# A change to a kernel

A Trainium2 kernel in raw Bass. Each change is traced through the code before it is run; then its result is given, and at the end why.

## The inputs

The reference program's inputs, by name, type and shape:

~~~text
x: float32 [6250, 512]
src: int32 [100000]
dst: int32 [100000]
L0_gnn_eps: float32 []
L0_gnn_W1: float32 [512, 1024]
L0_gnn_b1: float32 [1024]
L0_gnn_g1: float32 [1024]
L0_gnn_be1: float32 [1024]
L0_gnn_W2: float32 [1024, 512]
L0_gnn_b2: float32 [512]
L0_gnn_g2: float32 [512]
L0_gnn_be2: float32 [512]
L1_gnn_W: float32 [512, 512]
L1_gnn_b: float32 [512]
L1_gnn_gamma: float32 [512]
L1_gnn_beta: float32 [512]
~~~

## The kernel

This version passes the check below. Parts that the changes do not touch are left out, as marked.

~~~python
import concourse.bass as bass
from concourse import mybir
from contextlib import ExitStack
F32 = mybir.dt.float32
F32R = mybir.dt.float32r
BF16 = mybir.dt.bfloat16
I16 = mybir.dt.int16
I32 = mybir.dt.int32
ALU = mybir.AluOpType
ACT = mybir.ActivationFunctionType
AX = mybir.AxisListType
BN_EPS = 1e-05
LN_EPS = 1e-05
P = 128
class Shapes:
    def __init__(self, n, d, e, h):
# ... lines 17 to 19 left out
        self.PAIRS = self.TILES // 2
        self.W = 2 * self.NT
# ... lines 22 to 28 left out
        assert self.CHUNKS % self.STRIDE == 0 and e % P
# ... lines 30 to 32 left out
        assert self.CHUNKS % self.SLOTS[0] == 0
        self.SPLIT = (8, 2)
# ... lines 35 to 40 left out
    def split_places(self, layer):
        return [2 * k + 1 for k in range(self.SPLIT[layer])]
# ... lines 43 to 62 left out
class Setup:
    def __init__(self, nc, z, m, sem, at, room):
        self.nc, self.z, self.m = nc, z, m
        T, R = z.TILES, z.ROW_BLOCKS
# ... lines 67 to 69 left out
        def sb(name, shape, dt=F32, size=4):
# ... lines 71 to 74 left out
            assert at - top <= room
# ... lines 76 to 91 left out
        self.first = sb("first", [1, T + 2])
# ... lines 93 to 104 left out
        self.src_ps = [m.bank(2)[:, 0:half], m.bank(3)[:, 0:P * R - half]]
        self.dst_ps = [m.bank(4)[:, 0:half], m.bank(5)[:, 0:P * R - half]]
        self.row_ps = m.bank(0)[0:1, 0:T + 2]
        self.falls_ps, self.shift_ps = m.bank(1)[0:1, 0:1], m.bank(1)[:, 1:2]
        self.first_ps, self.weight_ps = m.bank(7)[0:T, 126:127], m.bank(7)[0:T, 127:128]
        self.vecs_ps = m.bank(7)[:, 0:m.VECS]
# ... lines 111 to 133 left out
    def sync(self, sp):
        z, m = self.z, self.m
        R = z.ROW_BLOCKS
# ... lines 137 to 145 left out
        for out, edges, after, landed in ((self.dst_rows, m.dst_d, 0, self.dst_in), (self.src_rows, m.src_d, 0, self.src_in),
                                          (self.next_rows, m.dst_d, 1, self.next_in)):
# ... lines 148 to 157 left out
    def scalar(self, act):
# ... lines 159 to 168 left out
        nc.scalar.activation(m.vecs[:], self.vecs_ps, ACT.Copy).then_inc(self.vecs_done, 1)
        act.wait_ge(self.vecs_done, 1)
    def gpsimd(self, pool):
        nc, z, m = self.nc, self.z, self.m
        T, R = z.TILES, z.ROW_BLOCKS
# ... lines 174 to 191 left out
        nc.gpsimd.sem_inc(self.waited, 1)
    def tensor(self, pe):
        nc, z, m = self.nc, self.z, self.m
        T, R = z.TILES, z.ROW_BLOCKS
# ... lines 196 to 202 left out
        for b in range(R):
            last = turn(self.dst_ps, self.dst_f, b)
        last.then_inc(self.dst_turned, 1)
        pe.wait_ge(self.compared, 1)
        for b in range(R):
            last = nc.tensor.matmul(self.row_ps, m.ones[:, 0:1], self.is_before[:, b, :], start=b == 0, stop=b == R - 1)
        last.then_inc(self.row_counted, 1)
        pe.wait_ge(self.src_made, 1)
        for b in range(1, R):
            last = turn(self.src_ps, self.src_f, b)
        last.then_inc(self.src_turned, 1)
# ... lines 214 to 224 left out
        for n, (a, b) in enumerate(((0, self.need_cut), (self.need_cut, z.CHUNKS))):
            last = nc.tensor.matmul(m.bank(4 + n)[0:1, 0:b - a], self.weight_column[:], self.at_least[:, a:b],
                                    start=True, stop=True)
        last.then_inc(self.need_summed, 1)
# ... lines 229 to 231 left out
    def vector(self, dve):
        nc, z, m = self.nc, self.z, self.m
        T, R = z.TILES, z.ROW_BLOCKS
# ... lines 235 to 239 left out
        first, flags = self.first, self.flags
# ... lines 241 to 250 left out
        nc.vector.sem_inc(self.dst_made, 1)
# ... lines 252 to 262 left out
        link(nc.vector.tensor_tensor(self.over[:], self.row_ps[:, 2:T + 2], first[:, 1:T + 1], ALU.subtract))
        nc.vector.tensor_tensor(self.weight[:], first[:, 0:T], first[:, 1:T + 1], ALU.subtract)
# ... lines 265 to 275 left out
        for out, base, more in ((m.groups, 1.0, z.ALL_GROUPS - 1.0), (m.rounds, 1.0, z.PAIRS - 1.0),
# ... lines 277 to 288 left out
        nc.vector.sem_inc(self.src_done, 1)
# ... lines 290 to 296 left out
        for n, (a, b) in enumerate(((0, self.need_cut), (self.need_cut, z.CHUNKS))):
            link(nc.vector.scalar_tensor_tensor(self.need[:, a:b], m.bank(4 + n)[0:1, 0:b - a], 2.0 - z.WINDOW,
                                                self.index[0:1, a:b], ALU.add, ALU.add))
        link(nc.vector.tensor_tensor(self.need_all[:], self.need_all[:], self.need[:], ALU.subtract))
        link(nc.vector.scalar_tensor_tensor(self.need[:], self.need_all[:], flags[:, 1:2], self.need[:], ALU.mult,
                                            ALU.add))
        for S, table in zip(z.SLOTS, m.need):
# ... lines 304 to 314 left out
        nc.vector.sem_inc(self.control_ready, 1)
def gather_phase(nc, z, m, layer):
    KM = z.KH if layer == 0 else z.KD
    OWN_PARTS = 16 * len(sprayed(z.NT))
    SPLIT = z.SPLIT[layer]
    WINDOW = z.WINDOW
    SPLIT_AT, ORDER = z.split_places(layer), z.order(layer)
    WHOLE_AT = [p for p in range(WINDOW) if p not in SPLIT_AT]
    HALVES = KM // 2
    USES = z.PAIRS * z.ALL_GROUPS
    S = z.SLOTS[layer]
# ... lines 326 to 330 left out
    assert PART <= CUT and ORDER[-1] in WHOLE_AT
# ... lines 332 to 338 left out
    with ExitStack() as ctx:
# ... lines 340 to 342 left out
        if layer == 0:
# ... lines 344 to 346 left out
            assert CUT <= z.W2_SLOTS
        else:
            ring = m.ring
        rows_hi, rows_lo = sb("rows_hi", [P, SPLIT, z.D], F32R), sb("rows_lo", [P, SPLIT, z.D], F32R)
        select = [sb(f"select{h}", [P, WINDOW - SPLIT, z.NT]) for h in range(2)]
        select_r = [sb(f"select_r{h}", [P, SPLIT, z.NT], F32R) for h in range(2)]
        local = [sb(f"local{h}", [P, WINDOW]) for h in range(2)]
        own = [sb(f"own{h}", [z.NT, z.D]) for h in range(2)]
        sums = [sb(f"sums{h}", [z.NT, z.D]) for h in range(2)]
        sumsT_hi = sb("sumsT_hi", [P, z.KD, z.W], F32R)
        sumsT_lo = sb("sumsT_lo", [P, z.KD, z.W], F32R)
        staged = m.staged[layer]
        if layer == 0:
            hidden = m.hidden
        else:
            edge_count = [sb(f"edge_count{h}", [P, 2, z.NT], BF16) for h in range(2)]
            lone = [sb(f"lone{h}", [z.NT, 1]) for h in range(2)]
        gathered = [sem(f"gathered{s}") for s in range(S)]
        landed = sem("landed")
        staged_in = two("staged_in")
        used = sem("used")
        local_done = two("local_done")
        select_done = two("select_done")
        split_hi = sem("split_hi")
        split_lo = sem("split_lo")
        split_used = sem("split_used")
        own_in = two("own_in")
        sums_done = two("sums_done")
        agg_zeroed = sem("agg_zeroed")
        counts_zeroed = sem("counts_zeroed")
        turned = sem("turned")
        hi_done = sem("hi_done")
        lo_done = sem("lo_done")
        product_done = sem("product_done")
        product_out = sem("product_out")
        out_done = sem("out_done")
        stats_done = sem("stats_done")
        last_stats = sem("last_stats")
        counted = two("counted")
        waited = sem("waited")
        ended = sem("ended")
        lone_done = sem("lone_done")
        weights_in = sem("weight_in")
        weights_hi = sem("weights_hi")
        weights_lo = sem("weights_lo")
        weight_turned = sem("weight_turned")
        w3_ps = m.banks(2, 2 + z.KD)
# ... lines 394 to 401 stand in the diff
            return blocks.rearrange("p k n -> p (k n)")
        def slot(s):
            return ring[:, s * z.D:(s + 1) * z.D]
        def within(engine, value, most, why):
            return nc.s_assert_within(engine.snap(value), 0, most, skip_runtime_bounds_check_because=why)
        def of_use(engine, i, groups, g):
            return within(engine, i * groups + g, USES - 1, "i and g count below the pairs and the groups")
        def first_chunk(engine, tile, g):
            first = engine.value_load(m.first[:, bass.ds(tile, 1)], min_val=0, max_val=z.CHUNKS - WINDOW)
            return within(engine, first + g * z.STRIDE, z.CHUNKS - WINDOW + 1, "first is 0 unless there is but one group")
        def of_chunk(engine, first, place):
            at = within(engine, (first + place) % S * z.D, (S - 1) * z.D, "a slot of the ring")
            return ring[:, bass.ds(at, z.D)]
        def tile_done(v, h):
            return 2 * PER_TILE * v + USED_START + PER_TILE * (h + 1)
        def tile_done_before(v, h):
            return 2 * PER_TILE * v + USED_START + PER_TILE * (h - 1)
        with nc.Block(name=f"gather{layer}") as block:
            @block.sync
            def _(sp):
                if layer == 0:
                    setup.sync(sp)
                    sp.wait_ge(setup.control_ready, 1)
                rounds = sp.value_load(m.rounds, min_val=1, max_val=z.PAIRS)
                def land(r, b, a, e):
                    for s in range(a, e):
                        sp.wait_ge(gathered[s], 16 * (r * (BLOCKS + (s < PART)) + b) + 16)
                        nc.sync.sem_inc(landed, 1)
                def stage(part, b):
                    a, e = STAGED[part]
                    sp.dma_start(staged[:, a:e], m.src_tab[:, bass.ds(b * S + a, e - a)]).then_inc(staged_in[part], 16)
                with sp.Fori(0, rounds) as r:
                    with sp.Fori(0, BLOCKS) as b:
                        for part in range(2):
                            land(r, b, *STAGED[part])
                            stage(part, b + 1)
                    if PART:
                        land(r, BLOCKS, 0, PART)
                        sp.wait_ge(staged_in[1], sp.snap(16 * STAGINGS * r + 16 * BLOCKS))
                        for part in range(2):
                            stage(part, 0)
                for part in range(2):
                    sp.wait_ge(staged_in[part], sp.snap(16 * STAGINGS * rounds))
                    nc.sync.sem_inc(ended, 1)
                if layer == 1:
                    groups = sp.value_load(m.groups, min_val=1, max_val=z.ALL_GROUPS)
                    sp.wait_ge(used, tile_done(groups * z.PAIRS - 1, 1))
                    nc.sync.sem_inc(ended, 1)
                    for b in range(2):
                        for out, from_ in m.loads_ahead(1, b):
                            sp.dma_start(out, from_).then_inc(m.own_ahead[1][b], 16)
            @block.gpsimd
            def _(pool):
                def gather(s):
                    nc.gpsimd.indirect_dma_start(
                        slot(s), None, table, bass.IndirectOffsetOnAxis(ap=staged[:, s:s + 1], axis=0)
                    ).then_inc(gathered[s], 16)
                def slots_of_block(r, b, most):
                    for part, (from_, to) in enumerate(STAGED):
                        if from_ >= most:
                            break
                        pool.wait_ge(staged_in[part], 16 * STAGINGS * r + 16 * b)
                        nc.gpsimd.sem_inc(waited, 1)
                        for a in range(from_, min(to, most), z.BLOCK):
                            e = min(a + z.BLOCK, to, most)
                            end = pool.value_load(m.need[layer][:, bass.ds(b * ENDS + a // z.BLOCK, 1)], min_val=0,
                                                  max_val=2 * WINDOW * z.ALL_GROUPS)
                            pool.wait_ge(used, (end + 1) // 2 + USED_START + r * (PER_TILE * 2 * z.ALL_GROUPS))
                            nc.gpsimd.sem_inc(waited, 1)
                            for s in range(a, e):
                                gather(s)
                if layer == 0:
                    setup.gpsimd(pool)
                for s in range(CUT):
                    gather(s)
                if layer == 0:
                    pool.wait_ge(setup.table_out, 16)
                    pool.wait_ge(setup.vecs_done, 1)
                    pool.wait_ge(setup.control_ready, 1)
                    nc.gpsimd.sem_inc(waited, 1)
                for s in range(CUT, S):
                    gather(s)
                rounds = pool.value_load(m.rounds, min_val=1, max_val=z.PAIRS)
                begin = pool.alloc_register(f"pool_begin{layer}")
                pool.reg_mov(begin, 1)
                with pool.Fori(0, rounds) as r:
                    with pool.Fori(pool.snap(begin, min_val=0, max_val=1), BLOCKS) as b:
                        slots_of_block(r, b, S)
                    if PART:
                        slots_of_block(r, BLOCKS, PART)
                    pool.reg_mov(begin, 0)
            @block.vector
            def _(dve):
# ... lines 495 to 500 stand in the diff
                dve.reg_mov(before, 0)
                nc.vector.memset(m.bank(1), 0.0).then_inc(agg_zeroed, 1)
                nc.vector.memset(own[1][:], 0.0).then_inc(own_in[1], OWN_PARTS)
                nc.vector.memset(sums[0][:], 0.0).then_inc(sums_done[0], 1)
                dve.wait_ge(agg_zeroed, 1)
                def low_weight(n, from_, hi, lo):
                    dve.wait_ge(weights_hi, n)
                    nc.vector.tensor_tensor(flat(lo), from_, flat(hi).bitcast(F32), ALU.subtract
                                            ).then_inc(weights_lo, 1)
                def selection(v, h, tile, first):
                    dve.wait_ge(used, tile_done_before(v, h))
                    base = m.tile_bases[:, bass.ds(tile + 1, 1)]
                    nc.vector.tensor_scalar(local[h][:, 0:WINDOW - 1], m.dst_t[:, bass.ds(first, WINDOW - 1)], base, None,
                                            ALU.subtract).then_inc(local_done[h], 1)
                    nc.vector.tensor_scalar(local[h][:, WINDOW - 1:], m.dst_t[:, bass.ds(first + (WINDOW - 1), 1)], base,
                                            m.shift[:, 0:1], ALU.subtract, ALU.add).then_inc(local_done[h], 1)
                    dve.wait_ge(local_done[h], 2 * v + 2)
                    split_local = local[h][:, 1:2 * SPLIT + 1].rearrange("p (k two) -> p k two", two=2)[:, :, 0:1]
                    nc.vector.tensor_tensor(select_r[h][:], m.column_ps[:, None, :].broadcast_to([P, SPLIT, z.NT]),
                                            split_local.broadcast_to([P, SPLIT, z.NT]), ALU.is_equal
                                            ).then_inc(select_done[h], 1)
                    whole_local = local[h][:, 0:2 * SPLIT].rearrange("p (k two) -> p k two", two=2)[:, :, 0:1]
                    nc.vector.tensor_tensor(select[h][:, 0:SPLIT, :], m.column_ps[:, None, :].broadcast_to([P, SPLIT, z.NT]),
                                            whole_local.broadcast_to([P, SPLIT, z.NT]), ALU.is_equal)
                    rest = WINDOW - 2 * SPLIT
                    nc.vector.tensor_tensor(select[h][:, SPLIT:, :], m.column_ps[:, None, :].broadcast_to([P, rest, z.NT]),
                                            local[h][:, 2 * SPLIT:, None].broadcast_to([P, rest, z.NT]), ALU.is_equal
                                            ).then_inc(select_done[h], 1)
                    if layer == 1:
                        dve.wait_ge(select_done[h], 2 * v + 2)
                        with nc.allow_low_precision(reason="counts up to WINDOW are exact in bfloat16"):
                            nc.vector.tensor_reduce(edge_count[h][:, 0, :],
                                                    select_r[h][:].bitcast(F32).rearrange("p k n -> p n k"),
                                                    AX.X, ALU.add)
                            nc.vector.tensor_reduce(edge_count[h][:, 1, :], select[h][:].rearrange("p k n -> p n k"),
                                                    AX.X, ALU.add).then_inc(counted[h], 1)
# ... lines 537 to 544 stand in the diff
                    dve.wait_ge(turned, reads + (2 if h == 0 else 1))
                    if layer == 0:
                        weight = m.self_weight[0:z.NT, :]
                    else:
                        nc.vector.tensor_scalar(lone[h][:], count_ps[0:z.NT, bass.ds(tile, 1)], 0.0, None,
                                                ALU.is_equal).then_inc(lone_done, 1)
                        dve.wait_ge(lone_done, 2 * reads + (2 if h == 0 else 1))
                        weight = lone[h][:]
                    nc.vector.scalar_tensor_tensor(sums[h][:], own[h][:], weight, m.bank(h)[0:z.NT, :], ALU.mult,
                                                   ALU.add).then_inc(sums_done[h], 1)
                def low_part(job):
                    dve.wait_ge(product_done, HALVES * job + 1)
                    for b in range(2):
                        dve.wait_ge(hi_done, 2 * job + b + 1)
                        half = slice(b * z.KD // 2, (b + 1) * z.KD // 2)
                        nc.vector.tensor_tensor(
                            sumsT_lo[:, half, :], turn_ps[:, b, 0:z.W * z.KD // 2].rearrange("p (k n) -> p k n", n=z.W),
                            sumsT_hi[:, half, :].bitcast(F32), ALU.subtract).then_inc(lo_done, 1)
                def statistics(job, pair, a, b):
                    for k in range(a, b):
                        dve.wait_ge(out_done, KM * job + k + 1)
                        from_ = hidden[:, k, :] if layer == 0 else m.h3T[:, k, bass.ds(pair * z.W, z.W)]
                        last = nc.vector.bn_stats(stats[:, k, bass.ds(pair * 6, 6)], from_)
                    return last
                if layer == 1:
                    nc.vector.tensor_copy(m.column_ps, m.column[:, 0:z.NT]).then_inc(agg_zeroed, 1)
                    dve.wait_ge(agg_zeroed, 2)
                    low_weight(1, flat(w3_ps), m.w3_hi[:], m.w3_lo[:])
                selection(0, 0, 0, first_chunk(dve, 0, 0))
                if layer == 0:
                    dve.wait_ge(weights_hi, 1)
                    for n in range(W_PARTS):
                        at = slice(n * z.D, (n + 1) * z.D)
                        nc.vector.tensor_tensor(flat(m.w1_lo[:])[:, at], m.weight_in[:, at],
                                                flat(m.w1_hi[:])[:, at].bitcast(F32), ALU.subtract).then_inc(weights_lo, 1)
                else:
                    dve.wait_ge(counts_zeroed, 1)
                with dve.Fori(0, z.PAIRS) as i:
                    with dve.Fori(0, groups) as g:
                        v = of_use(dve, i, groups, g)
                        pair = dve.snap(before, min_val=0, max_val=z.PAIRS - 1)
                        first = [first_chunk(dve, tiles(i, h), g) for h in range(2)]
                        read_sums(v, tiles(pair, 1), 1)
                        low_rows(v, 0, first[0], 0, 2)
                        low_part(v)
                        low_rows(v, 0, first[0], 2, 5)
                        selection(v, 1, tiles(i, 1), first[1])
                        low_rows(v, 0, first[0], 5, SPLIT)
                        read_sums(v, tiles(i, 0), 0)
                        low_rows(v, 1, first[1], 0, 4)
                        next_pair = within(dve, (v + 1) // groups, z.PAIRS, "v counts below pairs times groups")
                        selection(v + 1, 0, tiles(next_pair, 0),
                                  first_chunk(dve, tiles(next_pair, 0), dve.snap((v + 1) % groups)))
                        low_rows(v, 1, first[1], 4, 6)
                        statistics(v, pair, 0, KM // 2)
                        low_rows(v, 1, first[1], 6, SPLIT)
                        statistics(v, pair, KM // 2, KM).then_inc(stats_done, 1)
                        dve.reg_mov(before, i)
                uses = dve.snap(groups * z.PAIRS)
                read_sums(uses, tiles(z.PAIRS - 1, 1), 1)
                low_part(uses)
                if layer == 0:
                    low_weight(2, m.weight_in[:], m.w2_hi[:], m.w2_lo[:])
                for k in range(KM):
                    statistics(uses, z.PAIRS - 1, k, k + 1).then_inc(last_stats, 1)
                    if k:
                        dve.wait_ge(last_stats, k)
                        nc.vector.bn_aggr(bn_tmp[:, k - 1, 0:2], stats[:, k - 1, :])
                dve.wait_ge(last_stats, KM)
                nc.vector.bn_aggr(bn_tmp[:, KM - 1, 0:2], stats[:, KM - 1, :])
            @block.tensor
            def _(pe):
                nc.tensor.sem_inc(used, USED_START)
                nc.tensor.sem_inc(split_used, SPLIT)
                nc.tensor.sem_inc(turned, 1)
                nc.tensor.sem_inc(product_done, 1)
                if layer == 0:
                    setup.tensor(pe)
                groups = pe.value_load(m.groups, min_val=1, max_val=z.ALL_GROUPS)
                per_pair = pe.value_load(m.per_pair, min_val=0, max_val=z.CHUNKS)
                last_place = pe.value_load(m.last_place, min_val=WINDOW - 2, max_val=WINDOW - 1)
                def agg(h):
                    return m.bank(h)[0:z.NT, :]
                def clear(i, h):
                    pe.wait_ge(sums_done[h], i * groups + 1)
                    nc.tensor.matmul(agg(h)[:, 0:1], m.zeros[:, 0:z.NT], m.ones[:, 0:1],
                                     start=True, stop=False, skip_group_check=True)
                def scatter(i, v, g, tile, h):
                    tile_use = pe.snap(2 * v + h)
                    first = first_chunk(pe, tile, g)
                    begin = pe.snap(i * per_pair + first + 1)
                    pe.wait_ge(sums_done[h], v + 1)
                    pe.wait_ge(select_done[h], 2 * v + 2)
# ... lines 638 to 644 stand in the diff
                                high.then_inc(used, 1)
                            nc.tensor.matmul(agg(h), select_r[h][:, k, :], rows_lo[:, k, :], start=False,
                                             stop=False, skip_group_check=True).then_inc(split_used, 1)
                        else:
                            if n + 1 == WINDOW and layer == 1:
                                pe.wait_ge(counted[h], v + 1)
                                for c in range(2):
                                    nc.tensor.matmul(count_ps[0:z.NT, bass.ds(tile, 1)], edge_count[h][:, c, :],
                                                     m.ones[:, 0:1], start=False, stop=c == 1, skip_group_check=True)
                            place = last_place if p + 1 == WINDOW else p
                            pe.wait_ge(landed, begin + place)
                            whole = nc.tensor.matmul(agg(h), select[h][:, WHOLE_AT.index(p), :], of_chunk(pe, first, place),
                                                     start=False, stop=n + 1 == WINDOW, skip_group_check=True)
                            if n % 2:
                                whole.then_inc(used, 1)
                        if n + 1 in PRODUCT_AT[h]:
                            product(v, PRODUCT_AT[h][n + 1])
                def turn(job):
                    pe.wait_ge(lo_done, 2 * job + 1)
                    for h in range(2):
                        pe.wait_ge(sums_done[h], job + 1)
                    for k in range(z.KD):
                        for h in range(2):
                            at = (k % (z.KD // 2)) * z.W + h * z.NT
# ... lines 669 to 681 stand in the diff
                            last = nc.tensor.matmul(out, w[:, k, o * P:(o + 1) * P], s[:, k, :], start=n == 0,
                                                    stop=n == len(parts) - 1)
                    last.then_inc(product_done, 1)
                if layer == 1:
                    pe.wait_ge(weights_in, 16 * z.KD)
                    for k in range(z.KD):
                        for o in range(z.KD):
                            last = nc.tensor.transpose(m.bank(2 + k)[:, o * P:(o + 1) * P],
                                                       w3_in[:, o * z.D + k * P:o * z.D + (k + 1) * P], m.ident[:])
                    last.then_inc(weight_turned, 1)
                    pe.wait_ge(weights_lo, 1)
                    nc.tensor.matmul(count_ps[0:z.NT, 0:z.TILES], m.zeros[:, 0:z.NT], m.ones[:],
                                     start=True, stop=False, skip_group_check=True).then_inc(counts_zeroed, 1)
                with pe.Fori(0, z.PAIRS) as i:
                    clear(i, 0)
                    clear(i, 1)
                    with pe.Fori(0, groups) as g:
                        v = of_use(pe, i, groups, g)
                        turn(v)
                        scatter(i, v, g, tiles(i, 0), 0)
                        scatter(i, v, g, tiles(i, 1), 1)
# ... lines 703 to 712 stand in the diff
                    act.wait_ge(setup.weight_in, 16 * z.KD)
                    nc.scalar.activation(flat(m.w1_hi[:]), m.weight_in[:], ACT.Copy).then_inc(weights_hi, 1)
                    act.wait_ge(setup.control_ready, 1)
                groups = act.value_load(m.groups, min_val=1, max_val=z.ALL_GROUPS)
                per_pair = act.value_load(m.per_pair, min_val=0, max_val=z.CHUNKS)
                before = act.alloc_register(f"act_before{layer}")
                act.reg_mov(before, 0)
                def load_own(v, tile, h):
                    act.wait_ge(sums_done[h], v + 1)
                    for a, b in sprayed(z.NT):
                        act.dma_start(own[h][a:b, :], table[bass.ds(tile * z.NT + a, b - a), :]).then_inc(own_in[h], 16)
                def high_part(job):
                    act.wait_ge(turned, job + 2)
                    act.wait_ge(product_done, HALVES * job + 1)
                    for b in range(2):
                        nc.scalar.activation(
                            sumsT_hi[:, b * z.KD // 2:(b + 1) * z.KD // 2, :],
                            turn_ps[:, b, 0:z.W * z.KD // 2].rearrange("p (k n) -> p k n", n=z.W),
                            ACT.Copy).then_inc(hi_done, 1)
# ... lines 732 to 747 stand in the diff
                        else:
                            nc.scalar.activation(m.h3T[:, o, bass.ds(pair * z.W, z.W)], from_, ACT.Relu,
# ... lines 750 to 756 stand in the diff
                    act.wait_ge(weights_lo, W_PARTS)
                    for k in range(z.KH):
                        act.dma_start(m.weight_in[:, k * z.D:(k + 1) * z.D], m.w2_d[k * P:(k + 1) * P, :]
                                      ).then_inc(weights_in, 16)
                else:
                    for k in range(z.KD):
                        act.dma_start(w3_in[:, k * z.D:(k + 1) * z.D], m.w3_d[k * P:(k + 1) * P, :]
                                      ).then_inc(weights_in, 16)
                    act.wait_ge(weight_turned, 1)
                    nc.scalar.activation(flat(m.w3_hi[:]), flat(w3_ps), ACT.Copy).then_inc(weights_hi, 1)
                with act.Fori(0, z.PAIRS) as i:
                    with act.Fori(0, groups) as g:
                        v = of_use(act, i, groups, g)
                        pair = act.snap(before, min_val=0, max_val=z.PAIRS - 1)
                        first = [first_chunk(act, tiles(i, h), g) for h in range(2)]
                        high_rows(i, v, 0, first[0], 0, 2)
                        high_part(v)
                        load_own(v, tiles(i, 0), 0)
                        load_own(v, tiles(i, 1), 1)
                        high_rows(i, v, 0, first[0], 2, 6)
                        read_product(v, pair, 0)
                        high_rows(i, v, 0, first[0], 6, SPLIT)
                        high_rows(i, v, 1, first[1], 0, 2)
                        read_product(v, pair, 1)
                        if layer == 0:
                            high_rows(i, v, 1, first[1], 2, 5)
                            read_product(v, pair, 2)
                            high_rows(i, v, 1, first[1], 5, SPLIT)
                            read_product(v, pair, 3)
                        act.reg_mov(before, i)
                uses = act.snap(groups * z.PAIRS)
                if layer == 0:
                    act.wait_ge(weights_in, 16 * z.KH)
                    act.wait_ge(used, tile_done(uses - 1, 0))
# ... lines 791 to 797 stand in the diff
        dve.wait_ge(act_sem, 1)
        nc.vector.reciprocal(scale[:], tmp[:, :, 2]).then_inc(dve_sem, 1)
        dve.wait_ge(dve_sem, 2)
        nc.vector.tensor_tensor(scale[:], scale[:], gamma, ALU.mult).then_inc(dve_sem, 1)
        dve.wait_ge(dve_sem, 3)
        nc.vector.tensor_tensor(bias[:], tmp[:, :, 0], scale[:], ALU.mult).then_inc(dve_sem, 1)
        dve.wait_ge(dve_sem, 4)
        nc.vector.tensor_tensor(bias[:], beta, bias[:], ALU.subtract).then_inc(dve_sem, 1)
    if act is not None:
        act.wait_ge(dve_sem, 1)
        nc.scalar.activation(tmp[:, :, 2], tmp[:, :, 1], ACT.Sqrt, bias=m.bn_eps[:, 0:1]).then_inc(act_sem, 1)
        act.wait_ge(dve_sem, 5)
def hidden_phase(nc, z, m):
    KK = z.KH // 2
    UNITS = 1 + z.PAIRS // 2
    assert z.PAIRS % 4 == 1 and z.KD == 4
    with ExitStack() as ctx:
        sb = lambda name, shape, dt=F32: ctx.enter_context(nc.sbuf_tensor(name, shape, dt))
        sem = PhaseSemaphores(nc, ctx, "hidden")
        two = lambda name: [sem(f"{name}{f}") for f in range(2)]
        act_f = [sb(f"act_f{f}", [P, 2, KK, z.W]) for f in range(2)]
        act_hi = [sb(f"act_hi{f}", [P, 2, KK, z.W], F32R) for f in range(2)]
        act_lo = [sb(f"act_lo{f}", [P, 2, KK, z.W], F32R) for f in range(2)]
        scale, bias = sb("scale1", [P, z.KH]), sb("bias1", [P, z.KH])
        loaded = two("loaded")
        rectified = two("rectified")
        hi_done = two("hi_done")
        lo_done = two("lo_done")
        used = sem("used")
        product_done = sem("product_done")
        out_done = sem("out_done")
        product_out = two("product_out")
        stats_done = sem("stats_done")
        bn_dve, bn_act = sem("bn_dve"), sem("bn_act")
        def out_ps(b, o, pairs):
            return m.bank(4 * b + o)[:, 0:pairs * z.W]
        def columns(u):
            return bass.ds((2 * u - 2) * z.W, 2 * z.W)
        last_columns = slice((z.PAIRS - 1) * z.W, z.PAIRS * z.W)
        with nc.Block(name="hidden") as block:
            @block.sync
            def _(sp):
                def load(u, f):
                    sp.dma_start(act_f[f][:].rearrange("p a k n -> p a (k n)"),
                                 m.hidden_d[bass.ds((2 * u - 2) * P, 2 * P), f * KK * z.W:(f + 1) * KK * z.W]
# ... lines 843 to 847 left out
                for b in range(2):
                    for out, from_ in m.loads_ahead(0, b):
                        sp.dma_start(out, from_).then_inc(m.own_ahead[0][b], 16)
# ... lines 851 to 855 left out
            def _(act):
                nc.scalar.sem_inc(product_out[0], 1)
                nc.scalar.sem_inc(product_out[1], 1)
                batch_norm_constants(nc, z, m, bn_dve, bn_act, None, act, m.g1, m.be1, scale, bias, z.KH, m.bn_tmp1)
                def rectify(u, f):
                    act.wait_ge(loaded[f], 16 * u)
                    for k in range(KK):
                        last = nc.scalar.activation(act_f[f][:, :, k, :], act_f[f][:, :, k, :], ACT.Relu,
                                                    scale=scale[:, f * KK + k:f * KK + k + 1],
                                                    bias=bias[:, f * KK + k:f * KK + k + 1])
                    last.then_inc(rectified[f], 1)
                def high_part(u, f):
# ... lines 868 to 872 left out
                    nc.scalar.activation(act_hi[f][:], act_f[f][:], ACT.Copy).then_inc(hi_done[f], 1)
                def first(f):
                    for k in range(KK):
                        last = nc.scalar.activation(m.hidden[:, f * KK + k, :], m.hidden[:, f * KK + k, :], ACT.Relu,
                                                    scale=scale[:, f * KK + k:f * KK + k + 1],
                                                    bias=bias[:, f * KK + k:f * KK + k + 1])
                    last.then_inc(rectified[f], 1)
                    act.wait_ge(rectified[f], 1)
                    nc.scalar.activation(act_hi[f][:, 0, :, :], m.hidden[:, f * KK:(f + 1) * KK, :], ACT.Copy
                                         ).then_inc(hi_done[f], 1)
                def read_out(u, b, pairs, to):
# ... lines 884 to 888 left out
                    nc.scalar.sem_inc(product_out[b], 1)
# ... lines 890 to 905 left out
            def _(dve):
                batch_norm_constants(nc, z, m, bn_dve, bn_act, dve, None, m.g1, m.be1, scale, bias, z.KH, m.bn_tmp1)
                def low_part(u, f):
                    dve.wait_ge(hi_done[f], u + 1)
                    nc.vector.tensor_tensor(act_lo[f][:], act_f[f][:], act_hi[f][:].bitcast(F32), ALU.subtract
                                            ).then_inc(lo_done[f], 1)
                def first(f):
                    dve.wait_ge(hi_done[f], 1)
                    nc.vector.tensor_tensor(act_lo[f][:, 0, :, :], m.hidden[:, f * KK:(f + 1) * KK, :],
                                            act_hi[f][:, 0, :, :].bitcast(F32), ALU.subtract).then_inc(lo_done[f], 1)
                def statistics(u, o):
                    dve.wait_ge(out_done, z.KD * u + o + 1)
                    for a in range(2):
                        pair = 2 * u - 2 + a
                        last = nc.vector.bn_stats(m.stats2[:, o, bass.ds(pair * 6, 6)],
                                                  m.h2T[:, o, bass.ds(pair * z.W, z.W)])
                    return last
# ... lines 923 to 925 left out
                for o in range(z.KD):
                    dve.wait_ge(out_done, o + 1)
                    nc.vector.bn_stats(m.stats2[:, o, (z.PAIRS - 1) * 6:], m.h2T[:, o, last_columns])
# ... lines 929 to 942 left out
            def _(pe):
                def half(u, b, f, pairs):
                    pe.wait_ge(lo_done[f], u + 1)
                    for o in range(z.KD):
# ... lines 947 to 949 left out
                        for k in range(KK):
                            for part, (w, s) in enumerate(((m.w2_hi, act_hi[f]), (m.w2_hi, act_lo[f]), (m.w2_lo, act_hi[f]))):
                                last = nc.tensor.matmul(
# ... lines 953 to 955 left out
                        if f == 1:
                            last.then_inc(product_done, 1)
                    return last
                def unit(u, b, n, pairs):
                    pe.wait_ge(product_out[b], n + 1)
# ... lines 961 to 966 left out
def rows_phase(nc, z, m, layer):
# ... lines 968 to 971 left out
    U = z.STEP_TILES
    STEPS = z.TILES // U
    SW = U * z.NT
    PARTS = 16 * len(sprayed(z.NT))
    BANKS = 8
    N_ACT = U - 2
    LAST = STEPS - 1
    assert STEPS >= 4 and z.D % 2 == 0
    with ExitStack() as ctx:
# ... lines 981 to 992 left out
        both = [sb(f"both{b}", [z.NT, U]) for b in range(2)]
# ... lines 994 to 1016 left out
        with nc.Block(name=f"rows{layer}") as block:
            @block.sync
            def _(sp):
# ... lines 1020 to 1022 left out
                def store(i, tiles):
# ... lines 1024 to 1026 left out
                for i in range(STEPS):
# ... lines 1028 to 1030 left out
                    if 1 <= i:
                        sp.wait_ge(norm_act, N_ACT * i)
                        sp.wait_ge(norm_pool, i)
                        store(i - 1, slice(0, U))
                sp.wait_ge(norm_dve, 1)
                store(LAST, slice(0, U - 2))
                sp.wait_ge(norm_act, N_ACT * LAST + 1)
                sp.wait_ge(norm_pool, LAST + 1)
                store(LAST, slice(U - 2, U))
# ... lines 1040 to 1042 left out
            def _(act):
                batch_norm_constants(nc, z, m, bn_dve, bn_act, None, act, gamma, beta, scale, bias, z.KD, tmp)
                def features(i, tiles=slice(0, U)):
                    from_ = featT[:, :, i * SW:(i + 1) * SW].rearrange("p k (n u) -> p k u n", u=U)
                    for k in range(z.KD):
                        last = nc.scalar.activation(normed[i % 2][:, k, tiles, :], from_[:, k, tiles, :],
                                                    ACT.Relu if layer == 0 else ACT.Identity,
                                                    scale=scale[:, k:k + 1], bias=bias[:, k:k + 1])
                    last.then_inc(normed_done, 1)
# ... lines 1052 to 1076 left out
            def _(pool):
# ... lines 1078 to 1082 left out
                def moments(i):
# ... lines 1084 to 1087 left out
                    nc.gpsimd.sem_inc(waited, 1)
                    nc.gpsimd.tensor_tensor(both[b][:], six[b][:, :, 1], six[b][:, :, 4], ALU.add)
                    link(nc.gpsimd.tensor_tensor(apart[:], six[b][:, :, 1], six[b][:, :, 4], ALU.subtract))
# ... lines 1091 to 1094 left out
                def norms(i, tiles):
# ... lines 1096 to 1098 left out
                    nc.gpsimd.sem_inc(waited, 1)
                    for u in tiles:
                        last = nc.gpsimd.tensor_scalar(done[i % 2][:, u, :], y[i % 3][:, u, :], inverse[i % 2][:, u:u + 1],
                                                       offset[i % 2][:, u:u + 1], ALU.mult, ALU.add)
                    last.then_inc(norm_pool, 1)
# ... lines 1104 to 1108 left out
            def _(pe):
                for i in range(STEPS):
                    for u in range(U):
# ... lines 1112 to 1115 left out
                        for k in range(z.KD):
                            last = nc.tensor.transpose(m.bank(n % BANKS)[0:z.NT, k * P:(k + 1) * P],
                                                       normed[i % 2][:, k, u, :], m.ident[:])
                        last.then_inc(turned, 1)
            @block.vector
            def _(dve):
# ... lines 1122 to 1136 left out
                def sums(i, u):
                    n = i * U + u
                    dve.wait_ge(turned, n + 1)
                    nc.vector.scalar_tensor_tensor(y[i % 3][:, u, :], own[i % 2][:, u, :], times,
                                                   m.bank(n % BANKS)[0:z.NT, 0:z.D], ALU.mult, ALU.add).then_inc(y_done, 1)
# ... lines 1142 to 1144 left out
                def mean_variance(i, u):
                    dve.wait_ge(six_done, i * U + u + 1)
                    last = nc.vector.bn_aggr(mean_var[:, u, :], six[i % 2][:, u, :])
                    if u == U - 1:
                        last.then_inc(aggr_done, 1)
# ... lines 1150 to 1171 left out
                for u in range(U - 2):
                    last = nc.vector.tensor_scalar(done[LAST % 2][:, u, :], y[LAST % 3][:, u, :],
                                                   inverse[LAST % 2][:, u:u + 1], offset[LAST % 2][:, u:u + 1],
                                                   ALU.mult, ALU.add)
                last.then_inc(norm_dve, 1)
class Memory:
    pass
def gnn_kernel(nc, x, src, dst, eps, w1, b1, g1, be1, w2, b2, g2, be2, w3, b3, g3, be3, out):
# ... lines 1180 to 1184 left out
    m.hidden_d = nc.dram_tensor("hidden_d", (z.PAIRS * P, z.KH * z.W), F32, kind="Internal").ap()
    m.x1_d = nc.dram_tensor("x1_d", (z.N, z.D), F32, kind="Internal").ap()
    with ExitStack() as ctx:
        def sb(name, shape, dt=F32, side="left", scope=ctx):
            return scope.enter_context(nc.sbuf_tensor(name, shape, dt, side=side))
        psum = ctx.enter_context(nc.psum_tensor("psum", [P, 8, 512], F32))
        m.hidden_stored = nc.alloc_semaphore("hidden_stored")
        m.bank = lambda b: psum[:, b, :]
        m.banks = lambda a, b: psum[:, a:b, :]
# ... lines 1194 to 1197 left out
        m.first = sb("first", [1, z.TILES + 1], I32)
# ... lines 1199 to 1219 left out
        of_layer0 = sb("of_layer0", [P, z.KH * z.W + z.KH * z.PAIRS * 6], scope=features)
        m.hidden = of_layer0[:, 0:z.KH * z.W].rearrange("p (k n) -> p k n", n=z.W)
        m.stats1 = of_layer0[:, z.KH * z.W:].rearrange("p (k n) -> p k n", n=z.PAIRS * 6)
        with ExitStack() as second:
            half = z.KH * z.D * 4
            assert 2 * half == z.W2_SLOTS * z.D * 4
# ... lines 1226 to 1234 left out
            m.stats2 = sb("stats2", [P, z.KD, z.PAIRS * 6], scope=second)
# ... lines 1236 to 1244 left out
        with ExitStack() as third:
            m.w3_hi = sb("w3_hi", [P, z.KD, z.D], F32R, scope=third)
            m.w3_lo = sb("w3_lo", [P, z.KD, z.D], F32R, scope=third)
            m.stats3 = sb("stats3", [P, z.KD, z.PAIRS * 6], scope=third)
# ... lines 1249 to 1266 left out
~~~

## The check

Each version is built for the chip and then run in the instruction-level simulator with its race detector on. The run must end, and the outputs must be finite and agree with the reference within bounds. A version can fail by a data race, a semaphore race, a deadlock, NaN or inf, wrong values, a read of memory that it has not written, or a refusal by the build. The simulator fills memory that was never written with NaN and refuses most reads of bytes that still belong to an earlier tile.

## Change 1, to the kernel above

~~~diff
--- before.py
+++ after.py
@@ -394,8 +394,13 @@
         if layer == 1:
             w3_in = m.h3T[:, 0, 0:z.KD * z.D]
         turn_ps = m.banks(2, 4)
-        prod_ps = m.banks(4, 6)
         count_ps = m.bank(7)
+        high_ps = [m.bank(5), m.bank(7)]
+        AHEAD = 2 if layer == 0 else 0
+        assert SPLIT % 2 == 0
+        PRODUCT_BANKS = 1 if layer == 0 else 2
+        def prod_ps(b, last):
+            return m.bank(4 if b % 2 == 0 or layer == 0 and not last else 0 if layer == 0 else 5)
         def tiles(i, h):
             return 2 * i + h
         def flat(blocks):
@@ -495,6 +500,8 @@
                 nc.vector.sem_inc(lo_done, 1)
                 nc.vector.sem_inc(stats_done, 1)
                 if layer == 0:
+                    nc.vector.sem_inc(split_lo, AHEAD)
+                if layer == 0:
                     setup.vector(dve)
                 groups = dve.value_load(m.groups, min_val=1, max_val=z.ALL_GROUPS)
                 before = dve.alloc_register(f"dve_before{layer}")
@@ -537,8 +544,9 @@
                 def low_rows(v, h, first, a, b):
                     for k in range(min(a, SPLIT), min(b, SPLIT)):
                         dve.wait_ge(split_hi, SPLIT * (2 * v + h) + k + 1)
-                        nc.vector.tensor_tensor(rows_lo[:, k, :], of_chunk(dve, first, SPLIT_AT[k]),
-                                                rows_hi[:, k, :].bitcast(F32), ALU.subtract).then_inc(split_lo, 1)
+                        high = high_ps[k % 2] if layer == 0 else rows_hi[:, k, :].bitcast(F32)
+                        nc.vector.tensor_tensor(rows_lo[:, k, :], of_chunk(dve, first, SPLIT_AT[k]), high, ALU.subtract
+                                                ).then_inc(split_lo, 1)
                 def read_sums(reads, tile, h):
                     dve.wait_ge(own_in[h], OWN_PARTS * reads + OWN_PARTS)
                     dve.wait_ge(used, tile_done(reads, 0) if h == 0 else tile_done_before(reads, 1))
@@ -638,7 +646,7 @@
                     for n, p in enumerate(ORDER):
                         if p in SPLIT_AT:
                             k = SPLIT_AT.index(p)
-                            pe.wait_ge(split_lo, SPLIT * tile_use + k + 1)
+                            pe.wait_ge(split_lo, SPLIT * tile_use + k + 1 + AHEAD)
                             high = nc.tensor.matmul(agg(h), select_r[h][:, k, :], rows_hi[:, k, :], start=False,
                                                     stop=False, skip_group_check=True)
                             if n % 2:
@@ -669,13 +677,13 @@
                             last = nc.tensor.transpose(turn_ps[:, k // (z.KD // 2), at:at + z.NT],
                                                        sums[h][:, k * P:(k + 1) * P], m.ident[0:z.NT, 0:z.NT])
                     last.then_inc(turned, 1)
-                def product(job, b):
+                def product(job, b, last=False):
                     if b == 0:
                         pe.wait_ge(lo_done, 2 * job + 3)
                         pe.wait_ge(weights_lo, W_PARTS)
-                    pe.wait_ge(product_out, HALVES * job + b + 1)
+                    pe.wait_ge(product_out, HALVES * job + b + (1 if layer == 1 or b == 0 or not last else 0))
                     for o in (2 * b, 2 * b + 1):
-                        out = prod_ps[:, b % 2, (o % 2) * z.W:(o % 2 + 1) * z.W]
+                        out = prod_ps(b, last)[:, (o % 2) * z.W:(o % 2 + 1) * z.W]
                         parts = [(w, s, k) for k in range(z.KD)
                                  for w, s in ((w_hi, sumsT_hi), (w_hi, sumsT_lo), (w_lo, sumsT_hi))]
                         for n, (w, s, k) in enumerate(parts):
@@ -703,10 +711,10 @@
                 uses = pe.snap(groups * z.PAIRS)
                 turn(uses)
                 for b in range(HALVES):
-                    product(uses, b)
+                    product(uses, b, last=True)
             @block.scalar
             def _(act):
-                nc.scalar.sem_inc(product_out, 2)
+                nc.scalar.sem_inc(product_out, PRODUCT_BANKS)
                 if layer == 0:
                     nc.scalar.sem_inc(m.hidden_stored, 16)
                     setup.scalar(act)
@@ -732,16 +740,21 @@
                 def high_rows(i, v, h, first, a, b):
                     for k in range(min(a, SPLIT), min(b, SPLIT)):
                         act.wait_ge(split_used, SPLIT * (2 * v + h) + k + 1)
+                        if layer == 0:
+                            act.wait_ge(split_lo, SPLIT * (2 * v + h) + k + 1)
                         act.wait_ge(landed, i * per_pair + first + (SPLIT_AT[k] + 1))
-                        nc.scalar.activation(rows_hi[:, k, :], of_chunk(act, first, SPLIT_AT[k]), ACT.Copy
-                                             ).then_inc(split_hi, 1)
-                def read_product(job, pair, b, store=True):
+                        high = nc.scalar.activation(rows_hi[:, k, :], of_chunk(act, first, SPLIT_AT[k]), ACT.Copy)
+                        if layer == 0:
+                            high = nc.scalar.activation(high_ps[k % 2].bitcast(F32R), of_chunk(act, first, SPLIT_AT[k]),
+                                                        ACT.Copy)
+                        high.then_inc(split_hi, 1)
+                def read_product(job, pair, b, last=False):
                     if layer == 0 and b == 0:
                         act.wait_ge(m.hidden_stored, 16 * job + 16)
                         act.wait_ge(stats_done, job + 1)
                     act.wait_ge(product_done, HALVES * job + b + 2)
                     for o in (2 * b, 2 * b + 1):
-                        from_ = prod_ps[:, b % 2, (o % 2) * z.W:(o % 2 + 1) * z.W]
+                        from_ = prod_ps(b, last)[:, (o % 2) * z.W:(o % 2 + 1) * z.W]
                         if layer == 0:
                             nc.scalar.activation(hidden[:, o, :], from_, ACT.Identity,
                                                  bias=m.b1[:, o:o + 1]).then_inc(out_done, 1)
@@ -750,7 +763,7 @@
                                                  bias=m.b3[:, o:o + 1]).then_inc(out_done, 1)
                     act.wait_ge(out_done, KM * job + 2 * b + 2)
                     nc.scalar.sem_inc(product_out, 1)
-                    if layer == 0 and b == HALVES - 1 and store:
+                    if layer == 0 and b == HALVES - 1 and not last:
                         act.dma_start(m.hidden_d[bass.ds(pair * P, P), :], hidden.rearrange("p k n -> p (k n)")
                                       ).then_inc(m.hidden_stored, 16)
                 if layer == 0:
@@ -791,7 +804,7 @@
                     nc.scalar.activation(flat(m.w2_hi[:]), m.weight_in[:], ACT.Copy).then_inc(weights_hi, 1)
                 high_part(uses)
                 for b in range(HALVES):
-                    read_product(uses, z.PAIRS - 1, b, store=False)
+                    read_product(uses, z.PAIRS - 1, b, last=True)
 def batch_norm_constants(nc, z, m, dve_sem, act_sem, dve, act, gamma, beta, scale, bias, blocks, tmp):
     if dve is not None:
         nc.vector.sem_inc(dve_sem, 1)
~~~

### Trace

1. Hunks in order.
 - Definitions: `high_ps = [m.bank(5), m.bank(7)]`, `AHEAD`, `PRODUCT_BANKS`, and a function `prod_ps(b, last)`.
 - DVE start: `sem_inc(split_lo, AHEAD)` in layer 0.
 - `low_rows`: subtracts a PSUM copy in layer 0.
 - `scatter`: the `split_lo` wait grows by AHEAD.
 - `product`: a `last` flag, a new `product_out` wait and new banks. The two tail loops pass `last=True`, and the ACT preset of `product_out` changes.
 - `high_rows`: a new `split_lo` wait, and a second activation into PSUM.
 - `read_product`: `store` becomes `last`, with the same banks function.

2. Bank choice. The expression parses as `4 if (b even or (layer 0 and not last)) else (0 if layer 0 else 5)`. Layer 0 in the loop always gives bank 4; the layer 0 tail gives 4, 0, 4, 0; layer 1 gives 4, 5. Layer 1 has preset 2 and a wait of `HALVES * job + b + 1`, which is the old protocol in full. The 2-D bank slice `(o % 2) * z.W` replaces the old 3-D index with the same columns.

3. Can a loop product in layer 0 overwrite bank 4 while ACT still reads it? HALVES is 4 and the preset is 1. Product number n = 4*job + b waits for `product_out` >= n+1, so n reads have ended. For n=0 the preset meets it; n=1 needs read 0; n=4 (job 1, b=0) needs read 3. ACT raises the count only after `act.wait_ge(out_done, KM * job + 2 * b + 2)`, so both activations are complete. That wait shuts the overwrite out.

4. Tail, job = uses. b=0 waits 4*uses+1: all earlier reads done. b=1 waits 4*uses+1, and writes bank 0. b=2 waits 4*uses+2: read 0 done, so bank 4 is free. b=3 waits 4*uses+3: read 1 done, so bank 0 is free. Is bank 0 free of aggregation at b=1? `turn(uses)` waits `sums_done[0]` >= uses+1; the memset gives 1 and each `read_sums(v, ., 0)` gives one, so the last DVE read of bank 0 has completed. No `clear` or `scatter` follows. The two column groups of a bank run one after the other with their own `start`, so clearing the bank's bits does no harm to a finished group.

5. Are the high banks protected? ACT waits `split_lo` >= 8t+k+1, with 2 preset. So 8t+k-1 lows are complete, that is, every low up to serial number 8t+k-2. With SPLIT even, that is exactly the previous user of bank k%2. t=0,k=0: >=1, preset. k=1: >=2, preset. k=2: >=3, low 0 done. t=1,k=0: >=9, seven lows, numbers 0 to 6, where number 6 used bank 5. While ACT writes one bank, DVE may read only the other; the Trainium skill's PSUM page says different banks run clean. DVE reads after `split_hi`, which rides on the second activation. Each tile still adds 8 to `split_hi`.

6. PE reads `rows_hi`, written by the first activation, which carries no increment. PE waits `split_lo` >= 8t+k+1+2, so low k is done, so the second activation is done. The skill's ScalarE queue is strict FIFO, and other printed loops also signal only on the last activation. For `rows_lo`, DVE's overwrite follows `split_hi`, which follows ACT's `split_used` wait, so the former PE reads are over. Ring slots are freed by PE increments of `used` that come after both readers of the row.

7. Does another user of banks 5 or 7 overlap in layer 0? Setup uses `dst_ps` and need sums in 5, and `first_ps`, `weight_ps`, `vecs_ps` in 7. ACT itself reads `vecs_ps` and waits `vecs_done`. Then `act.wait_ge(setup.control_ready, 1)` stands ahead of the loop; DVE issues that increment at the end of its setup, after the need sums were consumed. The readers of `first_ps` and `weight_ps` are not printed. `count_ps` is bank 7 but its matmuls stand under `layer == 1`. `m.column_ps` is also not printed; in layer 1 banks 0, 1, 2 to 5 and 7 are all written by PE while DVE reads it, which leaves bank 6.

8. Semaphore race on `split_lo`? Every increment comes from DVE: the preset first, then lows in order. A threshold such as 3 needs low 0 whatever the schedule.

9. Operand legality. D is 512 by `z.KD == 4`, so a row fills 512 fp32 words, one bank. ACT writes a 4-byte dtype to PSUM; DVE takes one PSUM input and one SBUF input; the bitcast keeps the size. Rounding to F32R is the same activation in both copies, so the difference is the same as before.

10. Deadlock: ACT now trails DVE. First trip: DVE `read_sums(0, ., 1)` passes on presets, and ACT highs 0,1 pass their `split_used` and `split_lo` waits on presets. DVE lows 0,1 follow, then PE's `turn(0)` after the sums, then ACT `high_part`, then DVE `low_part`. ACT highs 2 to 5 need lows 0 to 3; lows 2 and 3 come after `low_part`, whose `hi_done` comes from the already issued `high_part`. ACT `read_product` 0 follows high 5. Product 1 needs only read 0.

11. Next, ACT highs 6,7 need lows 4,5, with `selection(v,1)` between them on DVE; that waits for `tile_done_before(v,1)`, the previous tile 1, already finished. ACT highs of tile 1 rows 0,1 need lows 6,7 of tile 0, which DVE does before `read_sums(v, ., 0)`. So read 1 can be reached while PE is still in tile 0. Highs 2 to 4 of tile 1 need lows 0 to 2 of tile 1, which follow `read_sums(v, ., 0)`, so PE must finish tile 0 first. A product needing read 2, that is product 3, must thus not stand in tile 0's `PRODUCT_AT` ahead of the tile's last matmul.

12. `PRODUCT_AT` is left out. ACT's printed order puts reads 2 and 3 among tile 1's rows, which fits products 2 and 3 there. Then product 2 needs read 1, already reachable, and product 3 needs read 2, issued after tile 1's high 4. ACT highs 5 to 7 need lows 3 to 5; lows 4,5 follow `selection(v+1, 0)`, which waits for tile 0 only. DVE `statistics(v, pair, 0, 4)` needs reads 0,1 and comes before lows 6,7, on which no high of this tile depends.

13. Middle trip: ACT highs 0,1 of v+1 need lows 6,7 of the previous tile 1. DVE reaches those after statistics of reads 0,1, with no need of ACT's next trip. Statistics 4 to 7 need reads 2,3, which ACT finishes before trip v+1. Product 0 of v+1 needs read 3 of v, which ACT runs before any high of v+1. No cycle shows.

14. Weighing: no fault was found. The riskiest new access is ACT's write of banks 5 and 7 against DVE's read two rows back; `act.wait_ge(split_lo, SPLIT * (2 * v + h) + k + 1)` with the preset of 2 closes it. The residual risk is a deadlock through the unseen `PRODUCT_AT`, then an unseen setup reader of bank 7. The forecast is a pass.

Verdict before the run: it passes the check (chance of passing: 82 in 100).

### Result

The version failed with a data race.

~~~text
PsumBankConflict: PSUM bank conflict (core 0): DVE READ(psum) and the earlier PE WRITE(psum) both use PSUM bank 0, partitions 0-31, and nothing orders them: the earlier instruction is PE instruction #108 and engine DVE is only synchronized with PE instructions through #88.
Prior Instruction I-1776 :  PE Matmult out=[dt.float32@psum_set+250:[[4096, 128], [1, 250]]] in=[dt.float32r@sumsT_lo_0_set+500:[[1000, 128], [1, 250]], dt.float32r@w1_hi_set+2432:[[4096, 128], [1, 128]]] start_tensor_calc=False stop_tensor_calc=False tile_size=(128, 128) tile_position=(0, 0) 
Current Instruction I-1064 : DVE TensorScalarPtr wait:S[gather0_turned]>=R[DVE_tmp_1061] out=[dt.float32@sums0_0_set:[[512, 125], [1, 512]]] in=[dt.float32@own0_0_set:[[512, 125], [1, 512]], dt.float32@self_weight_set:[[1, 125], [1, 1]], dt.float32@psum_set:[[4096, 125], [1, 512]]] op0=AluOpType.mult reverse0=False op1=AluOpType.add reverse1=False apply_transpose=False is_tensor_scalar_addr=False is_scalar_tensor_tensor=True is_tensor_tensor_scan=False negate_second_output=False  update:S[gather0_sums_done0]++1
~~~

## Trying a fix

The PE write is a layer 0 matmul. `w1_hi` offset 2432 is 2 * 1024 + 3 * 128, so k = 2 and o = 3, hence b = 1; output offset 250 is the second column group, but in bank 0. In `product`, the new flag `last` is rebound by `last = nc.tensor.matmul(...)`. After o = 2 it holds an instruction, which is truthy, so `prod_ps(b, last)` gives bank 0 for o = 3 even inside the loop. There DVE still has to read bank 0 for `sums[0]`; it is synchronized through PE #88, not #108. ACT reads bank 4, since `read_product` keeps its flag. A repair must keep the flag intact across both values of o. Renaming the matmul's result does so and keeps both callers; extra waits would leave the wrong bank. No other printed function of the change rebinds its flag.

~~~diff
--- before.py
+++ after.py
@@ -688,7 +688,7 @@
                                  for w, s in ((w_hi, sumsT_hi), (w_hi, sumsT_lo), (w_lo, sumsT_hi))]
                         for n, (w, s, k) in enumerate(parts):
-                            last = nc.tensor.matmul(out, w[:, k, o * P:(o + 1) * P], s[:, k, :], start=n == 0,
-                                                    stop=n == len(parts) - 1)
-                    last.then_inc(product_done, 1)
+                            mm = nc.tensor.matmul(out, w[:, k, o * P:(o + 1) * P], s[:, k, :], start=n == 0,
+                                                  stop=n == len(parts) - 1)
+                    mm.then_inc(product_done, 1)
                 if layer == 1:
                     pe.wait_ge(weights_in, 16 * z.KD)
~~~

With the flag intact, every loop product of layer 0 writes bank 4 for both column groups, and bank 0 is used only after `turn(uses)` has waited for the last `sums_done[0]`. PE and ACT then name the same bank. The increment stays on the last matmul, so no count changes. What remains is a fault that the early stop hid: a deadlock through the unseen `PRODUCT_AT`, or an unseen setup use of bank 7. Both look unlikely, so a pass is expected. Chance of passing: 88 in 100.

The patched version passed the check.

The pass confirms that the rebound flag was the fault and that no second one stood behind it in this check; the patched version was not run on a chip. The patch cures the fault, adds no wait and gives up no part of the change. The forecast says "bank 0 is used only after `turn(uses)`"; that holds for products alone, since `agg(0)` uses bank 0 throughout the loop.

## Why change 1 failed

The deciding rule is Python's and shows in the code: a parameter is a local name, an assignment to it in the body replaces the flag for every later use in that call, and an instruction object counts as true. Before the change `product` had no such parameter and picked its bank by `b % 2`, so its local `last` could choose nothing.

A chip would be harmed (not run). The stray product has `start=n == 0`, and by the Trainium skill's PSUM page such a first matmul overwrites its own columns, here 250 to 499 of bank 0, so DVE can read product values there in place of sums, or collide with the write. It also clears the bank's written bits, so a scatter into bank 0 that follows before the next `clear` no longer adds to all of the earlier sums. For `o` = 3 ACT meanwhile reads columns 250 to 499 of bank 4, where this product wrote nothing and `o` = 1 left its result.

The trace in hindsight. Step 2 went wrong: "Layer 0 in the loop always gives bank 4". It evaluated `prod_ps` with the default False and assumed that the flag kept that value through the function. Running `o` = 2 and then `o` = 3 for b = 1 through the printed body shows the switch of bank.

Step 3 inherits the error: its `product_out` argument covers bank 4 only, while half of product 1 and of product 3 goes elsewhere. Step 4's bank 0 check looked only at the tail, where the flag is true anyway. Step 1 listed "a `last` flag" without comparing it with names already assigned in `product`. Step 14 then ranked the high-bank handshake as the riskiest access; its counts in step 5 recount correctly. The deadlock through `PRODUCT_AT` and the setup reader of bank 7 that step 14 feared did not show in the run of the patched version.

To carry over. When a change adds a flag parameter to a function, look for an assignment to that name in its body, and run any inner loop that uses the flag for a second trip with the rebound value.
